# Cross-attention, then self-attention, mixture-of-experts and feed-forward, per batch item

A Trainium2 kernel in raw Bass, and a series of changes to it. Each change is traced through the code, then its result is given.

Five engine streams each run a loop over the `B` = 8 batch items, after a prologue that loads weights, builds identity and mask tiles and stores projected keys and values to DRAM. TensorE writes the eight PSUM banks of `ps`, ScalarE and VectorE read them out, Pool does residual adds and inverse square roots, and the sync queue moves most of the data, with the expert weights loaded from ScalarE's queue. All ordering between engines is by hand-placed semaphores that are never reset: `PER` gives the increments per iteration of each semaphore in `sems`, `need` waits for `b * per[name] + k`, and `before` waits for all increments of earlier iterations. `STEPS` interleaves attention steps with expert steps, and `x1` carries the residual stream from the `x_in` load to the `out` store.

## The inputs

The reference program's inputs, by name, type and shape:

~~~text
x: float32 [8, 512, 256]
ctx_1024: float32 [8, 64, 256]
L0_xattn_Wq: float32 [256, 16, 64]
L0_xattn_bq: float32 [16, 64]
L0_xattn_Wk: float32 [256, 16, 64]
L0_xattn_bk: float32 [16, 64]
L0_xattn_Wv: float32 [256, 16, 64]
L0_xattn_bv: float32 [16, 64]
L0_xattn_Wo: float32 [16, 64, 256]
L0_xattn_bo: float32 [256]
L0_ffn_wq: float32 [256, 256]
L0_ffn_wk: float32 [256, 256]
L0_ffn_wv: float32 [256, 256]
L0_ffn_wo: float32 [256, 256]
L0_ffn_w1: float32 [256, 1024]
L0_ffn_w2: float32 [1024, 256]
L0_ffn_w3: float32 [256, 1024]
L0_ffn_attn_norm_w: float32 [256]
L0_ffn_ff_norm_w: float32 [256]
L0_ffn_moe_norm_w: float32 [256]
L0_ffn_router_w: float32 [256, 8]
L0_ffn_ew1: float32 [8, 256, 256]
L0_ffn_ew2: float32 [8, 256, 256]
L0_ffn_ew3: float32 [8, 256, 256]
~~~

## The kernel

This version passes the check below. Parts that the changes do not touch are left out, as marked.

~~~python
from contextlib import ExitStack
import concourse.bass as bass
from concourse import mybir
ALU = mybir.AluOpType
ACT = mybir.ActivationFunctionType
AX = mybir.AxisListType
F32 = mybir.dt.float32
BF16 = mybir.dt.bfloat16
P = 128
B, S, D = 8, 512, 256
T = S // P
KD = D // P
CH, CHD, CK = 16, 64, 64
PAIRS = CH // 2
H, HD = 16, 16
HB = P // HD
NREP = 6
KREP = NREP * HD
MROWS = 3
G = H // 4
FF = 1024
FB = FF // P
E, EH = 8, 256
EB = EH // P
EPS = 1e-5
MASKED = -1e30
Q_PART = (0, 0, 1, 1, 0, 2)
K_PART = (0, 1, 0, 1, 2, 0)
PER = dict(
    x_in=16, kv_in=64, mv1=1, rstd1=1, xn1=4, xT1=2, xnT=2,
    m_ps=4, m_act=2, m_dve=2, bqk_ps=2, bqk_sb=2, vw_ps=4, vw_act=2, vw_dve=2,
    sc_ps=4, sc_add=4, sc_max=4, sc_sub=4, sc_exp=4, sc_sum=4, sc_rec=4, sc_nrm=4,
    pT_ps=8, pT_sb=8, pv_ps=4, xb=1, x1=4, mv2=4, rstd2=4, xn2=4, xT2=2, xn2T=2,
    qk_ps=4, part1=4, rest1=4, part2=4, part3=4, v_ps=4, v_sb=4, lg=4, q_out=96, k_out=96, rep_q=96, rep_k=96,
    gmax=1, gexp=1, gate=1,
    a_ps=32, a_max=32, m_part=1, mT_ps=1, mT_sb=1, m_row=48,
    b_ps=20, b_exp=20, av_ps=4, av_sb=4, avT_ps=4, o_rec=4, o_nrm=4,
    oT_ps=2, oT_sb=2, wo_ps=4, wo_sq=4, wo_ri=4, wo_n=4, h=4, hT_ps=2, hT_sb=2,
    mu_ps=16, mu_th=16, mu_u=16, mu_g=16, md_ps=16, md_acc=16,
    mo_sq=1, mo_ri=1, mo_y=4,
    fu_ps=8, fu_th=8, fu_u=8, fu_g=8, fd_ps=4, fd_sq=4, fd_ri=4, fd_n=4, y=4, out=16,
    pool_step=22, dve_step=11, stats=5,
)
def moe_steps():
    ups = [("up", e, m) for e in range(E) for m in range(EB)]
    downs = [("down", e, t2) for e in range(E) for t2 in range(2)]
    steps = ups[:3]
    for u, d in zip(ups[3:] + [None] * 3, downs):
        steps.append(d)
        if u:
            steps.append(u)
    return steps + downs[len(ups):]
def attention_schedule():
    moe = moe_steps()
    steps = []
    def experts(n):
        for _ in range(min(n, len(moe))):
            steps.append(moe.pop(0))
    for hp in range(H // 2):
# ... lines 60 to 77 left out
STEPS = attention_schedule()
def score_segments(j):
    order = (0, 1, 3, 2) if j % 2 == 0 else (2, 0, 1, 3)
    at = j * 1280
    found = []
    for kb in order:
        n = S - kb * P
        found.append((kb, at, n))
        at += n
    return found
def xattn_ffn(nc, A, out):
    per = PER
    counted = {}
    with ExitStack() as ctx:
        def sb(name, shape, dt=F32):
            return ctx.enter_context(nc.sbuf_tensor(name, shape, dt))
        sems = {n: ctx.enter_context(nc.semaphore(n)) for n in per}
        kv_out = [ctx.enter_context(nc.semaphore(f"p0_kv_out{i}")) for i in range(4)]
        p0 = {n: ctx.enter_context(nc.semaphore("p0_" + n)) for n in (
            "w_early", "w_late", "ident", "const", "tr_ps", "tr_sb", "kv_ps", "kv_sb", "bq", "bk")}
        e_in = [ctx.enter_context(nc.semaphore(f"e_in{i}")) for i in range(2)]
        wo_c = sb("wo_c", [P, PAIRS, D])
# ... lines 100 to 118 left out
        mask_kq = sb("mask_kq", [P, P], BF16)
        neg_half = sb("neg_half", [P, T])
        k_bd = sb("k_bd", [P, PAIRS, P])
        v_bd = sb("v_bd", [P, PAIRS, P])
        big = sb("big", [P, 2 * 5120])
        bigf = big[:, :]
        def part(a, n):
            return bigf[:, a:a + n]
# ... lines 127 to 152 left out
        rest = sb("rest", [P, 2, S])
        q_rep = sb("q_rep", [P, H, S], BF16)
        k_rep = sb("k_rep", [P, H, S], BF16)
        gT = q_rep[:, :, :].rearrange("p h n -> p (h n)").bitcast(F32).rearrange("p (m n) -> p m n", m=FB)
        v_aug = sb("v_aug", [P, T, H, 32])
        mg = sb("mg", [P, 2, EB, S])
        th = sb("th", [P, 2, S])
        uu = sb("uu", [P, 2, S])
        av = sb("av", [P, S])
        st1 = sb("st1", [P, T, 6])
        st2 = sb("st2", [P, T, 6])
        mv1 = sb("mv1", [P, T, 2])
        mv2 = sb("mv2", [P, T, 2])
        rs1 = sb("rs1", [P, T])
        rs2 = sb("rs2", [P, T])
        ve = sb("ve", [P, 24, T])
        cmax = sb("cmax", [P, 2, CH])
        csum = sb("csum", [P, 2, CH])
        crec = sb("crec", [P, 2, CH])
        lg = sb("lg", [P, T, E])
        g_a = sb("g_a", [P, T, E])
        g_b = sb("g_b", [P, T, E])
        g_s = sb("g_s", [P, T, 8])
        gate = sb("gate", [P, T, E])
        g1 = sb("g1", [P, T])
        g2 = sb("g2", [P, T])
        nm = sb("nm", [P, T, H])
        nr = sb("nr", [P, T, H])
        nparts = sb("nparts", [P, T, P], BF16)
        npart = nparts[:, :, 0:MROWS * H].rearrange("p t (r h) -> p t r h", r=MROWS)
        eps = sb("eps", [P, 2, T])
        spare = sb("spare", [P, 1])
        mT = sb("mT", [MROWS * H, S], BF16)
        orec = sb("orec", [P, T, 4])
        ss = sb("ss", [P, 3, T])
        ri = sb("ri", [P, 3, T])
        squares = th[:, :, :].rearrange("p i n -> p (i n)").rearrange("p (t d) -> p t d", t=T)
        ps = ctx.enter_context(nc.psum_tensor("ps", [P, 8 * 512], F32))
        def bank(i, n=512, at=0, count=1):
            return ps[:, i * 512 + at:i * 512 + at + n]
        kt_d = nc.dram_tensor("kt_d", (PAIRS, P, B * CK), F32, kind="Internal").ap()
        parts_d = nc.dram_tensor("parts_d", (3, 2, KD, P, S), BF16, kind="Internal").ap()
        vt_d = nc.dram_tensor("vt_d", (PAIRS, P, B * CK), F32, kind="Internal").ap()
        def done(ins, name, n=1):
            counted[name] = counted.get(name, 0) + n
            return ins.then_inc(sems[name], n)
        def need(eng, b, name, k):
            eng.wait_ge(sems[name], b * per[name] + k)
        def before(eng, b, name):
            eng.wait_ge(sems[name], b * per[name])
        def carry_wait():
            nc.vector.memset(spare[:, :], 0.0)
        x_v = A["x"].rearrange("b (t p) d -> b p t d", p=P)
        y_v = out.rearrange("b (t p) d -> b p t d", p=P)
        block = ctx.enter_context(nc.Block())
        @block.sync
        def _(sp):
            for k in range(KD):
                rows = slice(k * P, (k + 1) * P)
                for dst, src in ((wk_c, "L0_xattn_Wk"), (wq_c, "L0_xattn_Wq"), (wv_c, "L0_xattn_Wv")):
                    sp.dma_start(dst[:, k, :], A[src].rearrange("m h d -> m (h d)")[rows, :]).then_inc(p0["w_early"], 16)
            sp.dma_start(ctx_in, A["ctx_1024"].rearrange("b k m -> (b k) m").rearrange("(t p) m -> p t m", p=P)).then_inc(p0["w_early"], 16)
            for dst, src in ((bq, "L0_xattn_bq"), (bk, "L0_xattn_bk"), (bv, "L0_xattn_bv")):
                sp.dma_start(dst[:, :], A[src].rearrange("h d -> (h d)").rearrange("(a p) -> p a", p=P),
                             allow_slow_non_contiguous=True).then_inc(p0["w_early"], 16)
            sp.dma_start(wo_c[:, :, :], A["L0_xattn_Wo"].rearrange("h d m -> (h d) m").rearrange("(a p) m -> p a m", p=P)).then_inc(p0["w_late"], 16)
            for dst, src in ((wq, "L0_ffn_wq"), (wk, "L0_ffn_wk"), (wo, "L0_ffn_wo"), (w1, "L0_ffn_w1"), (w3, "L0_ffn_w3"), (w2, "L0_ffn_w2")):
                sp.dma_start(dst[:, :, :], A[src].rearrange("(k p) n -> p k n", p=P)).then_inc(p0["w_late"], 16)
            sp.dma_start(wv[:, :, 0:D], A["L0_ffn_wv"].rearrange("(k p) n -> p k n", p=P)).then_inc(p0["w_late"], 16)
            sp.dma_start(wv[:, :, D:D + E], A["L0_ffn_router_w"].rearrange("(k p) n -> p k n", p=P)).then_inc(p0["w_late"], 16)
            for dst, src in ((bo_bc, "L0_xattn_bo"), (aw_bc, "L0_ffn_attn_norm_w"), (fw_bc, "L0_ffn_ff_norm_w"), (mw_bc, "L0_ffn_moe_norm_w")):
                sp.dma_start(dst[:, :], A[src].partition_broadcast(P)).then_inc(p0["w_late"], 16)
            for i in range(2 * PAIRS):
                sp.wait_ge(p0["kv_sb"], i + 1)
                dst = (kt_d, vt_d)[i % 2]
                sp.dma_start(dst[i // 2, :, :], kv_st[:, i % 4, :]).then_inc(kv_out[i % 4], 16)
            for i in range(4):
                sp.wait_ge(kv_out[i], 16 * 2 * PAIRS // 4)
            sp.wait_ge(p0["const"], 9)
            with sp.Fori(0, B, 1) as b:
                before(sp, b, "vw_ps")
                for dst, src in ((k_bd, kt_d), (v_bd, vt_d)):
                    for i in range(2):
                        half = slice(i * CHD, (i + 1) * CHD)
                        done(sp.dma_start(dst[half, :, i * CK:(i + 1) * CK],
                                          src.rearrange("a p n -> p a n")[half, :, bass.ds(b * CK, CK)]), "kv_in", 16)
                before(sp, b, "out")
                done(sp.dma_start(x1[:, :, :], x_v[bass.ds(b, 1), :, :, :].rearrange("a p t d -> p (a t) d")), "x_in", 16)
                for a in range(4):
                    for i, name in enumerate(("part1", "part2", "part3")):
                        need(sp, b, name, a + 1)
                        done(sp.dma_start(parts_d[i, a // 2, a % 2, :, :], parts[i][:, a, :]), ("q_out", "k_out")[a // 2], 16)
                before(sp, b, "fd_ps")
                for which, part_of, rep, out_name, name in ((0, Q_PART, q_rep, "q_out", "rep_q"), (1, K_PART, k_rep, "k_out", "rep_k")):
                    need(sp, b, out_name, per[out_name])
                    for j in range(NREP):
                        src = parts_d[part_of[j], which, :, :, :].rearrange("a (h d) n -> d (a h) n", d=HD)
                        done(sp.dma_start(rep[j * HD:(j + 1) * HD, :, :], src), name, 16)
                need(sp, b, "mT_sb", 1)
                for r in range(MROWS):
                    done(sp.dma_start(q_rep[KREP + r:KREP + r + 1, :, :], mT[r * H:(r + 1) * H, :]), "m_row", 16)
                need(sp, b, "y", T)
                done(sp.dma_start(y_v[bass.ds(b, 1), :, :, :].rearrange("a p t d -> p (a t) d"), x1[:, :, :]), "out", 16)
            sp.wait_ge(sems["out"], 16 * B)
        @block.gpsimd
        def _(pool):
            nc.gpsimd.memset(ident[:, :], 0.0).then_inc(p0["ident"], 1)
            nc.gpsimd.memset(ident_b[:, :], 0.0).then_inc(p0["ident"], 1)
            nc.gpsimd.memset(mask_qk[:, :], 0.0).then_inc(p0["ident"], 1)
            nc.gpsimd.memset(mask_kq[:, :], 0.0).then_inc(p0["ident"], 1)
            pool.wait_ge(p0["ident"], 4)
            for m in (ident, ident_b):
                nc.gpsimd.affine_select(out=m[:, :], in_=m[:, :], compare_op=ALU.not_equal, fill=1.0, base=0,
                                        pattern=[[-1, P]], channel_multiplier=1).then_inc(p0["ident"], 1)
            nc.gpsimd.affine_select(out=mask_qk[:, :], in_=mask_qk[:, :], compare_op=ALU.is_ge, fill=MASKED, base=0,
                                    pattern=[[-1, P]], channel_multiplier=1).then_inc(p0["ident"], 1)
            nc.gpsimd.affine_select(out=mask_kq[:, :], in_=mask_kq[:, :], compare_op=ALU.is_ge, fill=MASKED, base=0,
                                    pattern=[[1, P]], channel_multiplier=-1).then_inc(p0["ident"], 1)
            nc.gpsimd.memset(neg_half[:, :], -0.5).then_inc(p0["const"], 1)
            nc.gpsimd.memset(eps[:, 0, :], EPS).then_inc(p0["const"], 1)
            nc.gpsimd.memset(eps[:, 1, :], D * EPS).then_inc(p0["const"], 1)
            nc.gpsimd.memset(nparts[:, :, :], 0.0).then_inc(p0["const"], 1)
            nc.gpsimd.memset(k_bd[:, :, :], 0.0).then_inc(p0["const"], 1)
            nc.gpsimd.memset(v_bd[:, :, :], 0.0).then_inc(p0["const"], 1)
            nc.gpsimd.memset(v_aug[:, :, :, :], 0.0).then_inc(p0["const"], 1)
            pool.wait_ge(p0["const"], 7)
            nc.gpsimd.memset(v_aug[:, :, :, HD:HD + 1], 1.0).then_inc(p0["const"], 1)
            pool.wait_ge(p0["const"], 8)
            nc.gpsimd.memset(k_rep[KREP:KREP + MROWS, :, :], 1.0).then_inc(p0["const"], 1)
            pool.wait_ge(p0["const"], 9)
            pool.wait_ge(p0["w_late"], 16 * 13)
            ntmp = [0]
            def inv_sqrt(dst, src, scale):
                n = src.shape[-1]
                ntmp[0] += 1
                done(nc.gpsimd.tensor_tensor(ve[:, ntmp[0], 0:n], src, eps[:, scale, 0:n], ALU.add), "pool_step")
                return ntmp[0]
            with pool.Fori(0, B, 1) as b:
                def rsqrt(dst, src, scale, name):
                    n = src.shape[-1]
                    k = inv_sqrt(dst, src, scale)
                    need(pool, b, "pool_step", k)
                    done(nc.gpsimd.tensor_tensor(dst, ve[:, k, 0:n], neg_half[:, 0:n], ALU.pow), name)
                need(pool, b, "mv1", 1)
                rsqrt(rs1[:, :], mv1[:, :, 1], 0, "rstd1")
                need(pool, b, "xn1", T)
                done(nc.gpsimd.tensor_tensor(x1[:, :, :], x1[:, :, :], bo_bc[:, :].unsqueeze(1).to_broadcast([P, T, D]), ALU.add), "xb")
                def crossed(t):
                    need(pool, b, "mv2", t + 1)
                    rsqrt(rs2[:, t:t + 1], mv2[:, t, 1:2], 0, "rstd2")
                for t in range(T):
                    need(pool, b, "sc_rec", t + 1)
                    v = s_sb[:, t % 2, :].rearrange("p (h k) -> p h k", h=CH)
                    done(nc.gpsimd.tensor_tensor(v, v, crec[:, t % 2, :].unsqueeze(2).to_broadcast([P, CH, CK]), ALU.mult), "sc_nrm")
                    if t >= 1:
                        crossed(t - 1)
                crossed(T - 1)
                for a in range(4):
                    need(pool, b, "part2", a + 1)
                    done(nc.gpsimd.tensor_tensor(parts[2][:, a, :], rest[:, a % 2, :], parts[1][:, a, :], ALU.subtract), "part3")
                for t in range(T):
                    need(pool, b, "wo_sq", t + 1)
                    rsqrt(ri[:, 0, t:t + 1], ss[:, 0, t:t + 1], 1, "wo_ri")
                    need(pool, b, "wo_n", t + 1)
                    done(nc.gpsimd.tensor_tensor(xn[:, t, :], xn[:, t, :], o_tok[:, t, :], ALU.add), "h")
                need(pool, b, "mo_sq", 1)
                rsqrt(ri[:, 1, :], ss[:, 1, :], 1, "mo_ri")
                for t in range(T):
                    need(pool, b, "mo_y", t + 1)
                    need(pool, b, "h", t + 1)
                    ntmp[0] += 1
                    done(nc.gpsimd.tensor_tensor(x1[:, t, :], x1[:, t, :], xn[:, t, :], ALU.add), "pool_step")
                    need(pool, b, "pool_step", ntmp[0])
                    ntmp[0] += 1
                    done(nc.gpsimd.tensor_tensor(x1[:, t, :], x1[:, t, :], acc[:, t, :], ALU.add), "pool_step")
                    xk = ntmp[0]
                    need(pool, b, "fd_sq", t + 1)
                    rsqrt(ri[:, 2, t:t + 1], ss[:, 2, t:t + 1], 1, "fd_ri")
                    need(pool, b, "fd_n", t + 1)
                    need(pool, b, "pool_step", xk)
                    done(nc.gpsimd.tensor_tensor(x1[:, t, :], x1[:, t, :], o_tok[:, t, :], ALU.add), "y")
        @block.tensor
        def _(pe):
# ... lines 336 to 339 left out
            blocks += [(wq_c[:, k, a * P:(a + 1) * P]) for k in range(KD) for a in range(PAIRS)]
            for i, src in enumerate(blocks):
                last = tr(bank(i // 4, P, i % 4 * P), src, ident[:, :])
                if i % 4 == 3:
                    last.then_inc(p0["tr_ps"], 1)
# ... lines 345 to 352 left out
            pe.wait_ge(p0["w_late"], 16 * 13)
            pe.wait_ge(p0["const"], 12)
            pe.wait_ge(p0["kv_sb"], 16)
            with pe.Fori(0, B, 1) as b:
                def turn(src, dst_bank, waits, name):
                    for t2 in range(2):
                        if t2 == 0 or True:
                            for w, c in waits(t2):
                                need(pe, b, w, c)
                        for k in range(KD):
                            for t in (2 * t2, 2 * t2 + 1):
                                last = tr(bank(dst_bank[t2], P, (k * 2 + t % 2) * P), src[:, t, k * P:(k + 1) * P], ident[:, :])
                        done(last, name)
                before(pe, b, "fd_n")
                turn(xn, (4, 7), lambda t2: [("xn1", 2 * t2 + 2)], "xT1")
                need(pe, b, "kv_in", 64)
# ... lines 369 to 380 left out
                for i in range(4):
                    need(pe, b, ("m_act", "m_dve")[i % 2], i // 2 + 1)
                    for a in range(2):
                        last = mm(bank(i, D, a * D), v_bd[:, 2 * i + a, :], wo_c[:, 2 * i + a, :], start=True, stop=True)
                    done(last, "vw_ps")
                def cross_scores(t):
                    for half in range(2):
                        i = t % 2 * 2 + half
                        if t < 2:
                            need(pe, b, ("vw_act", "vw_dve")[i % 2], i // 2 + 1)
                        else:
                            need(pe, b, "sc_add", t - 1)
                        for k in range(KD):
                            last = mm(bank(i), xnT[:, k, t * P:(t + 1) * P], m_sb[:, k, half * 512:(half + 1) * 512], start=(k == 0), stop=(k == KD - 1))
                    done(last, "sc_ps")
# ... lines 396 to 432 left out
                for t in range(T):
                    if t >= 2:
                        need(pe, b, "v_sb", t - 1)
                        need(pe, b, "lg", t - 1)
                    for k in range(KD):
                        last = mm(bank(5 + t % 2, D + E), xn2T[:, k, t * P:(t + 1) * P], wv[:, k, :], start=(k == 0), stop=(k == KD - 1))
                    done(last, "v_ps")
                need(pe, b, "rest1", 4)
                need(pe, b, "part1", 4)
                need(pe, b, "v_sb", T)
                need(pe, b, "lg", T)
                need(pe, b, "x1", T)
                nmax = 0
                for step in STEPS:
                    if step[0] == "max":
                        hp = step[1]
                        if hp == 0:
                            need(pe, b, "rep_q", per["rep_q"])
                            need(pe, b, "rep_k", per["rep_k"])
                        for t in range(T):
                            if nmax >= 2:
# ... lines 454 to 467 left out
                    elif step[0] == "score":
                        g, u = step[1:]
                        n = g * 5 + u
                        if n == 0:
                            need(pe, b, "m_row", per["m_row"])
                            need(pe, b, "a_max", 32)
                        if n >= 2:
# ... lines 475 to 484 left out
                    elif step[0] == "value":
# ... lines 486 to 491 left out
                        for kb in range(T):
                            for j in range(4):
                                at = [a for k, a, _ in score_segments(j) if k == kb][0]
                                w = S - kb * P
                                last = mm(ps[32 * j:32 * j + 32, 4 * 512 + kb * P:5 * 512], v_aug[:, kb, 4 * g + j, :],
                                          prob[:, g % 2, at:at + w], start=(kb == 0), stop=(kb == T - 1),
                                          skip_group_check=True, tile_position=(0, 32 * j))
                        done(last, "av_ps")
                    elif step[0] == "out_t":
                        g = step[1]
# ... lines 502 to 516 left out
                    elif step[0] == "down":
# ... lines 518 to 522 left out
                        for t in (2 * t2, 2 * t2 + 1):
                            for m in range(EB):
                                last = mm(bank(7, D, t % 2 * D), mg[:, e % 2, m, t * P:(t + 1) * P], ew[:, e % 2, 2, m, :], start=(m == 0), stop=(m == EB - 1))
                        done(last, "md_ps")
                need(pe, b, "b_exp", 20)
                turn(o_tok, (0, 1), lambda t2: [("o_nrm", G)], "oT_ps")
# ... lines 529 to 548 left out
                for t in range(T):
                    if t >= 2:
                        need(pe, b, "fd_n", t - 1)
                    for m in range(FB):
                        last = mm(bank(2 + t % 2, D), gT[:, m, t * P:(t + 1) * P], w2[:, m, :], start=(m == 0), stop=(m == FB - 1))
                    done(last, "fd_ps")
        @block.scalar
        def _(act):
            fn = nc.scalar.activation
            for i in range(6):
                act.wait_ge(p0["tr_ps"], i + 1)
                src = bank(i)
                if i < 2:
                    fn(ctxT[:, i, :], src, ACT.Copy).then_inc(p0["tr_sb"], 1)
                else:
                    k, a0 = (i - 2) // 2, (i - 2) % 2 * 4
                    fn(wqT[:, a0:a0 + 4, k * P:(k + 1) * P], src.rearrange("p (a n) -> p a n", a=4), ACT.Copy).then_inc(p0["tr_sb"], 1)
            for i in range(2 * PAIRS):
                act.wait_ge(p0["kv_ps"], i + 1)
# ... lines 568 to 571 left out
                if i % 2 == 0:
                    fn(kv_st[:, i % 4, :], bank(6 + i % 2), ACT.Identity, bias=bk[:, i // 2:i // 2 + 1], scale=CHD ** -0.5).then_inc(p0["kv_sb"], 1)
                else:
                    fn(kv_st[:, i % 4, :], bank(6 + i % 2), ACT.Identity, bias=bv[:, i // 2:i // 2 + 1]).then_inc(p0["kv_sb"], 1)
            act.wait_ge(p0["kv_sb"], 16)
            for i in range(4):
                act.wait_ge(kv_out[i], 16 * 2 * PAIRS // 4)
            with act.Fori(0, B, 1) as b:
                def spread(dst, banks, src_name, name):
                    for t2 in range(2):
                        need(act, b, src_name, t2 + 1)
                        done(fn(dst[:, :, t2 * 2 * P:(t2 + 1) * 2 * P], bank(banks[t2]).rearrange("p (k n) -> p k n", k=KD), ACT.Copy), name)
                def load_expert(e):
                    if e >= 2:
                        need(act, b, "md_ps", 2 * (e - 2) + 2)
                    elif e >= 0:
                        act.wait_ge(sems["md_ps"], b * per["md_ps"])
                    for i, w in enumerate(("L0_ffn_ew1", "L0_ffn_ew3", "L0_ffn_ew2")):
                        act.dma_start(ew[:, e % 2, i, :, :], A[w][e, :, :].rearrange("(k p) n -> p k n", p=P)).then_inc(e_in[e % 2], 16)
                load_expert(0)
                load_expert(1)
                spread(xnT, (4, 7), "xT1", "xnT")
                for i in (0, 2):
                    need(act, b, "m_ps", i + 1)
                    if i == 0:
                        before(act, b, "av_ps")
                    k, half = i // 2, i % 2
                    done(fn(m_sb[:, k, 0:512], bank(i), ACT.Copy), "m_act")
                for i in range(2):
                    need(act, b, "bqk_ps", i + 1)
                    done(fn(bqk[:, i * 512:(i + 1) * 512], bank(5 + i), ACT.Copy), "bqk_sb")
                for i in (0, 2):
                    need(act, b, "vw_ps", i + 1)
                    done(fn(vw[:, 2 * i:2 * i + 2, :], bank(i).rearrange("p (a n) -> p a n", a=2), ACT.Copy), "vw_act")
                def cross_exp(t):
                    need(act, b, "sc_sub", t + 1)
                    done(fn(s_sb[:, t % 2, :], s_sb[:, t % 2, :], ACT.Exp), "sc_exp")
# ... lines 609 to 612 left out
                    for half in range(2):
                        need(act, b, "pT_ps", 2 * t + half + 1)
                        if t >= 2:
                            need(act, b, "pv_ps", t - 1)
                        done(fn(pT[:, t % 2, half * 512:(half + 1) * 512], bank(5 + half), ACT.Copy), "pT_sb")
                spread(xn2T, (5, 6), "xT2", "xn2T")
                for a in range(4):
                    need(act, b, "qk_ps", a + 1)
                    done(fn(parts[0][:, a, :], bank(a), ACT.Copy, scale=(HD ** -0.5 if a < 2 else 1.0)), "part1")
                    if a >= 1:
                        need(act, b, "rest1", a)
                        done(fn(parts[1][:, a - 1, :], rest[:, (a - 1) % 2, :], ACT.Copy), "part2")
                need(act, b, "rest1", 4)
                done(fn(parts[1][:, 3, :], rest[:, 1, :], ACT.Copy), "part2")
                for t in range(T):
                    need(act, b, "lg", t + 1)
                    done(fn(v_aug[:, t, :, 0:HD], bank(5 + t % 2, D).rearrange("p (h d) -> p h d", h=H), ACT.Copy), "v_sb")
                need(act, b, "gmax", 1)
                done(fn(g_b[:, :, :], g_a[:, :, :], ACT.Exp), "gexp")
                for step in STEPS:
                    if step[0] == "score":
                        g, u = step[1:]
                        n = g * 5 + u
                        need(act, b, "b_ps", n + 1)
                        if u == 0 and g >= 2:
                            need(act, b, "av_ps", g - 1)
                        done(fn(prob[:, g % 2, u * 1024:(u + 1) * 1024], ps[:, n % 2 * 1024:n % 2 * 1024 + 1024], ACT.Exp), "b_exp")
                    elif step[0] == "value":
                        g = step[1]
                        need(act, b, "av_ps", g + 1)
                        if g >= 1:
                            need(act, b, "avT_ps", g)
                        done(fn(av[:, :], bank(4), ACT.Copy), "av_sb")
                    elif step[0] == "up":
# ... lines 647 to 649 left out
                        if n >= 2:
                            need(act, b, "mu_u", n - 1)
                        done(fn(th[:, n % 2, :], bank(5), ACT.Tanh, scale=0.5), "mu_th")
                    elif step[0] == "down":
                        e, t2 = step[1:]
# ... lines 655 to 666 left out
                for m in range(FB):
                    need(act, b, "fu_ps", m + 1)
                    if m >= 2:
                        need(act, b, "fu_u", m - 1)
                    done(fn(th[:, m % 2, :], bank((5, 0)[m % 2]), ACT.Tanh, scale=0.5), "fu_th")
                need(act, b, "fu_u", FB)
                for t in range(T):
                    need(act, b, "fd_ps", t + 1)
                    done(fn(squares[:, t, :], bank(2 + t % 2, D), ACT.Square, accum_out=ss[:, 2, t:t + 1]), "fd_sq")
        @block.vector
        def _(dve):
# ... lines 678 to 680 left out
            dve.wait_ge(p0["w_late"], 16 * 13)
            dve.wait_ge(p0["const"], 9)
            for w in (aw_bc, fw_bc, mw_bc):
                v.tensor_scalar(w[:, :], w[:, :], float(D) ** 0.5, None, ALU.mult).then_inc(p0["const"], 1)
            dve.wait_ge(p0["const"], 12)
            for i in range(4):
                dve.wait_ge(kv_out[i], 16 * 2 * PAIRS // 4)
            with dve.Fori(0, B, 1) as b:
                before(dve, b, "av_ps")
                v.tensor_copy(bq_bc, bq[:, :].unsqueeze(2).to_broadcast([P, PAIRS, P])).then_inc(p0["bq"], 1)
                need(dve, b, "x_in", 16)
# ... lines 692 to 700 left out
                need(dve, b, "mv1", 1)
                before(dve, b, "y")
                for t in range(T):
                    done(v.tensor_scalar(xn[:, t, :], x1[:, t, :], mv1[:, t, 0:1], rs1[:, t:t + 1], ALU.subtract, ALU.mult), "xn1")
# ... lines 705 to 707 left out
                for i in (1, 3):
                    need(dve, b, "vw_ps", i + 1)
                    done(v.tensor_copy(vw[:, 2 * i:2 * i + 2, :], bank(i).rearrange("p (a n) -> p a n", a=2)), "vw_dve")
                def cross_shift(t):
                    need(dve, b, "sc_ps", t + 1)
                    if t == 0:
                        need(dve, b, "bqk_sb", 2)
                    if t >= 2:
                        need(dve, b, "pT_ps", 2 * (t - 2) + 2)
                    s3 = s_sb[:, t % 2, :].rearrange("p (h k) -> p h k", h=CH)
                    done(v.tensor_tensor(s_sb[:, t % 2, :], ps[:, t % 2 * 1024:t % 2 * 1024 + 1024], bqk, ALU.add), "sc_add")
                    need(dve, b, "sc_add", t + 1)
                    done(v.tensor_reduce(cmax[:, t % 2, :], s3, AX.X, ALU.max), "sc_max")
                    need(dve, b, "sc_max", t + 1)
                    done(v.tensor_tensor(s3, s3, cmax[:, t % 2, :].unsqueeze(2).to_broadcast([P, CH, CK]), ALU.subtract), "sc_sub")
                def cross_sum(t):
                    need(dve, b, "sc_exp", t + 1)
                    if t >= 2:
                        need(dve, b, "sc_nrm", t - 1)
                    s3 = s_sb[:, t % 2, :].rearrange("p (h k) -> p h k", h=CH)
                    done(v.tensor_reduce(csum[:, t % 2, :], s3, AX.X, ALU.add), "sc_sum")
                    need(dve, b, "sc_sum", t + 1)
                    done(v.reciprocal(crec[:, t % 2, :], csum[:, t % 2, :]), "sc_rec")
                def crossed(t):
                    need(dve, b, "pv_ps", t + 1)
                    need(dve, b, "xb", 1)
                    done(v.tensor_tensor(x1[:, t, :], x1[:, t, :], bank((4, 7)[t % 2], D), ALU.add), "x1")
                    need(dve, b, "x1", t + 1)
                    done(v.bn_stats(st2[:, t, :], x1[:, t, :]), "stats")
                    need(dve, b, "stats", 2 + t)
                    carry_wait()
                    done(v.bn_aggr(mv2[:, t, :], st2[:, t, :]), "mv2")
                def normed(t):
                    need(dve, b, "rstd2", t + 1)
                    need(dve, b, "mv2", t + 1)
                    need(dve, b, "xT1", 2)
                    done(v.tensor_scalar(xn[:, t, :], x1[:, t, :], mv2[:, t, 0:1], rs2[:, t:t + 1], ALU.subtract, ALU.mult), "xn2")
# ... lines 745 to 761 left out
                for t in range(T):
                    need(dve, b, "v_ps", t + 1)
                    done(v.tensor_copy(lg[:, t, :], bank(5 + t % 2, E, D)), "lg")
                need(dve, b, "lg", T)
                c = [0]
                def link(ins):
                    c[0] += 1
                    done(ins, "dve_step")
                    need(dve, b, "dve_step", c[0])
                link(v.tensor_reduce(g1[:, :], lg[:, :, :], AX.X, ALU.max))
                done(v.tensor_tensor(g_a[:, :, :], lg[:, :, :], g1[:, :].unsqueeze(2).to_broadcast([P, T, E]), ALU.subtract), "gmax")
                need(dve, b, "gexp", 1)
                link(v.tensor_reduce(g1[:, :], g_b[:, :, :], AX.X, ALU.add))
                link(v.reciprocal(g2[:, :], g1[:, :]))
                link(v.tensor_tensor(g_a[:, :, :], g_b[:, :, :], g2[:, :].unsqueeze(2).to_broadcast([P, T, E]), ALU.mult))
# ... lines 777 to 789 left out
                for step in STEPS:
# ... lines 791 to 814 left out
                    elif step[0] == "up":
                        e, m = step[1:]
                        n = e * EB + m
                        need(dve, b, "mu_th", n + 1)
                        done(v.scalar_tensor_tensor(uu[:, n % 2, :], th[:, n % 2, :], 1.0, bank(5), ALU.add, ALU.mult), "mu_u")
                        need(dve, b, "mu_u", n + 1)
                        if e >= 2 and m == 0:
# ... lines 822 to 854 left out
_INS = ['x', 'ctx_1024', 'L0_xattn_Wq', 'L0_xattn_bq', 'L0_xattn_Wk', 'L0_xattn_bk', 'L0_xattn_Wv', 'L0_xattn_bv',
# ... lines 856 to 858 left out
def kernel(**inputs):
# ... lines 860 to 864 left out
    for name in _INS:
        a = np.ascontiguousarray(inputs[name])
        arrays[f"in_{name}"] = a
        args[name] = nc.dram_tensor(f"in_{name}", a.shape, mybir.dt.from_np(a.dtype), kind="ExternalInput").ap()
    out = nc.dram_tensor("out_x", (B, S, D), F32, kind="ExternalOutput").ap()
# ... lines 870 to 873 left out
~~~

## The check

Each version is built for the chip and then run in the instruction-level simulator with its race detector on. The run must end, and the outputs must be finite and agree with the reference within bounds. A version can fail by a data race (a PSUM bank conflict among them), a semaphore race, a deadlock, NaN or inf, wrong values, a read of memory that it has not written, or a refusal by the build. The simulator fills memory that was never written with NaN and refuses most reads of bytes that still belong to an earlier tile.

## Change 1, to the kernel above

~~~diff
--- before.py
+++ after.py
@@ -41,6 +41,7 @@
     fu_ps=8, fu_th=8, fu_u=8, fu_g=8, fd_ps=4, fd_sq=4, fd_ri=4, fd_n=4, y=4, out=16,
     pool_step=22, dve_step=11, stats=5,
 )
+AHEAD = dict(vw_ps=1, out=16, fd_ps=1, fd_n=1, av_ps=1, y=1, md_ps=1)
 def moe_steps():
     ups = [("up", e, m) for e in range(E) for m in range(EB)]
     downs = [("down", e, t2) for e in range(E) for t2 in range(2)]
@@ -197,9 +198,9 @@
             counted[name] = counted.get(name, 0) + n
             return ins.then_inc(sems[name], n)
         def need(eng, b, name, k):
-            eng.wait_ge(sems[name], b * per[name] + k)
+            eng.wait_ge(sems[name], b * per[name] + k + AHEAD.get(name, 0))
         def before(eng, b, name):
-            eng.wait_ge(sems[name], b * per[name])
+            eng.wait_ge(sems[name], b * per[name] + AHEAD[name])
         def carry_wait():
             nc.vector.memset(spare[:, :], 0.0)
         x_v = A["x"].rearrange("b (t p) d -> b p t d", p=P)
@@ -253,9 +254,11 @@
                     done(sp.dma_start(q_rep[KREP + r:KREP + r + 1, :, :], mT[r * H:(r + 1) * H, :]), "m_row", 16)
                 need(sp, b, "y", T)
                 done(sp.dma_start(y_v[bass.ds(b, 1), :, :, :].rearrange("a p t d -> p (a t) d"), x1[:, :, :]), "out", 16)
-            sp.wait_ge(sems["out"], 16 * B)
+            sp.wait_ge(sems["out"], AHEAD["out"] + 16 * B)
         @block.gpsimd
         def _(pool):
+            for name, n in AHEAD.items():
+                pool.sem_inc(sems[name], n)
             nc.gpsimd.memset(ident[:, :], 0.0).then_inc(p0["ident"], 1)
             nc.gpsimd.memset(ident_b[:, :], 0.0).then_inc(p0["ident"], 1)
             nc.gpsimd.memset(mask_qk[:, :], 0.0).then_inc(p0["ident"], 1)
~~~

The Pool engine adds the counts in `AHEAD` to seven semaphores at its start, and `need`, `before` and the final `out` wait add the same counts. Two things are to be checked: whether the direct `md_ps` wait in `load_expert` still keeps the `ew` loads behind their last readers, and whether `pool.sem_inc` can safely share these semaphores, `out` included, with their other incrementers.

For experts 0 and 1 `load_expert` asks `md_ps` for 16 × `b`, and `md_ps` now starts at 1, so the wait can pass with one down group of the previous iteration still open. Down groups run in order of expert and half, so that group is (7, 1), after every up step; it reads `ew` slot 1. Slot 0's last group, (6, 1), is the fourteenth of sixteen and is covered. For slot 1, the scalar engine ended the previous iteration at `need(act, b, "fd_ps", t + 1)` with `t` = 3, which asks for all four `fd_ps` groups plus the added 1. PE issues those after every step, and the Trainium skill's TensorE page says matmuls complete in program order. Group (7, 1) has finished before the loads.

Elsewhere a threshold `b * per[name] + k` plus the added count needs the same real increments, since Pool adds that count once, behind no wait. For `out`, `before(sp, b, "out")` at `b` = 0 asks for 16, which only Pool supplies, because no store is issued yet. Eight stores then bring it to 16 + 128 = 144, the final threshold. Each store adds 16 in all, and only one is in flight at a time, since `before(sp, b, "out")` waits for all earlier ones.

Verdict: it passes the check.

Result: the version passed the check.

## Change 2, on top of change 1

~~~diff
--- before.py
+++ after.py
@@ -588,7 +588,7 @@
                     if e >= 2:
                         need(act, b, "md_ps", 2 * (e - 2) + 2)
                     elif e >= 0:
-                        act.wait_ge(sems["md_ps"], b * per["md_ps"])
+                        before(act, b, "md_ps")
                     for i, w in enumerate(("L0_ffn_ew1", "L0_ffn_ew3", "L0_ffn_ew2")):
                         act.dma_start(ew[:, e % 2, i, :, :], A[w][e, :, :].rearrange("(k p) n -> p k n", p=P)).then_inc(e_in[e % 2], 16)
                 load_expert(0)
~~~

In `load_expert`, the direct wait on `md_ps` for experts 0 and 1 becomes `before(act, b, "md_ps")`, which adds `AHEAD["md_ps"]` to the threshold. Two things are to be checked: whether `md_ps` can reach that threshold in every iteration, the first included, without needing these loads, and whether reaching it means the previous iteration's matmuls have finished reading both `ew` slots.

`before(act, b, "md_ps")` asks for 16 × `b` + `AHEAD["md_ps"]`, that is 1 at `b` = 0 and 17 at `b` = 1. Pool adds the 1 at the head of its stream, behind no wait, so iteration 0 needs nothing from PE. From then on PE raises `md_ps` once per down step, 8 experts × 2 halves = 16 per iteration. The 16 × `b` increments that are asked for belong to iterations before `b`. They depend on loads issued in those iterations, and none depends on the loads behind this wait. The threshold is reachable every time.

Pool contributes exactly 1, so reaching 16 × `b` + 1 takes all sixteen down groups of each earlier iteration. Each increment sits on a group's last matmul, which reads `ew[:, e % 2, 2, m, :]`. Slot 0 is last used by group (6, 1) and slot 1 by group (7, 1), the sixteenth. In `moe_steps` the last up step comes after the thirteenth down step and before the fourteenth. The Trainium skill's TensorE page has matmuls complete in program order, so every read of both slots is over when the loads are issued.

Verdict: it passes the check.

Result: the version passed the check.

## Change 3, on top of change 1

~~~diff
--- before.py
+++ after.py
@@ -254,11 +254,9 @@
                     done(sp.dma_start(q_rep[KREP + r:KREP + r + 1, :, :], mT[r * H:(r + 1) * H, :]), "m_row", 16)
                 need(sp, b, "y", T)
                 done(sp.dma_start(y_v[bass.ds(b, 1), :, :, :].rearrange("a p t d -> p (a t) d"), x1[:, :, :]), "out", 16)
-            sp.wait_ge(sems["out"], AHEAD["out"] + 16 * B)
+            sp.wait_ge(sems["out"], 16 * B)
         @block.gpsimd
         def _(pool):
-            for name, n in AHEAD.items():
-                pool.sem_inc(sems[name], n)
             nc.gpsimd.memset(ident[:, :], 0.0).then_inc(p0["ident"], 1)
             nc.gpsimd.memset(ident_b[:, :], 0.0).then_inc(p0["ident"], 1)
             nc.gpsimd.memset(mask_qk[:, :], 0.0).then_inc(p0["ident"], 1)
~~~

The Pool engine's `sem_inc` loop is removed and the final `out` wait returns to `16 * B`, while `need` and `before` still add the `AHEAD` counts. Two things are to be checked: whether `before(sp, b, "vw_ps")` at `b` = 0 can be met by increments that do not depend on it, and whether `y` can reach the count that `need(sp, b, "y", T)` asks for.

At `b` = 0, `before(sp, b, "vw_ps")` asks for 0 + `AHEAD["vw_ps"]` = 1, and every semaphore now starts at 0. Only PE's matmuls on `v_bd` raise `vw_ps`. In PE's stream they stand behind `need(pe, b, "kv_in", 64)`, and the four `kv_in` DMAs are issued by the sync engine after its `vw_ps` wait. So the sync engine waits for PE and PE for the sync engine. PE in fact stops sooner, at `before(pe, b, "fd_n")`, which asks for 1; `fd_n` marks the read-out of the `fd_ps` groups, which PE writes at the end of its loop. The vector engine stops at the head of its loop, where `before(dve, b, "av_ps")` asks for 1; PE raises `av_ps` only in its value steps, behind both of PE's waits. The scalar engine's first `spread` needs `xT1`, which PE raises after the `fd_n` wait.

For `y`, Pool makes 4 increments per iteration, 32 in all, while `need(sp, b, "y", T)` at `b` = 7 asks for 28 + 4 + 1 = 33. That count is unreachable too, but the sync engine never gets so far, because every circle above closes at the start of iteration 0.

Verdict: it deadlocks.

Result: the version deadlocked.

~~~text
DeadlockException: Deadlock detected!
simulate(): machine quiescent with 8 timeline(s) still parked — deadlock:
  Core 0: DVE waits for PE, PE waits for DVE.
  The program has branches, so an instruction said to be still to come may never run.
  Core 0: DVE is stuck at I-2067 (TensorCopy, kernel.py:691): av_ps (Sem156) is 0 and must be >= 1. PE I-1165 (Matmult, kernel.py:497) would add 1, but comes 478 instructions after I-508, where PE is stuck; 3 more instructions would add to it.
  Core 0: PE is stuck at I-508 (RegisterAlu, just before kernel.py:365): fd_n (Sem186) is 0 and must be >= 1. DVE I-2677 (TensorScalarPtr, kernel.py:854) would add 1, but comes 334 instructions after I-2067, where DVE is stuck; 3 more instructions would add to it.
[cut]
~~~
